# A change to a kernel

A Trainium2 kernel in Tile for eight cores. Each change is traced through the code before it is run; then its result is given, and at the end why.

## The inputs

From the reference program:

~~~python
kernel_name = 'mk_prb_d1_jaxref_r8_5c60a5'
~~~

The reference program's inputs, by name, type and shape, before any split over the cores:

~~~text
L0_attn_x: bfloat16 [16, 256, 128]
L0_attn_Wq: bfloat16 [128, 128]
L0_attn_bq: bfloat16 [128]
L0_attn_Wk: bfloat16 [128, 128]
L0_attn_bk: bfloat16 [128]
L0_attn_Wv: bfloat16 [128, 128]
L0_attn_bv: bfloat16 [128]
L0_attn_Wo: bfloat16 [128, 128]
L0_attn_bo: bfloat16 [128]
L0_attn_R: bfloat16 [8, 8]
L0_ffn_router_w: bfloat16 [8, 128]
L0_ffn_w1: bfloat16 [8, 512, 128]
L0_ffn_b1: bfloat16 [8, 512]
L0_ffn_w2: bfloat16 [8, 128, 512]
L0_ffn_b2: bfloat16 [8, 128]
~~~

## The kernel

This version passes the check below.

~~~python
import math
from concourse import mybir
BF = mybir.dt.bfloat16
F32 = mybir.dt.float32
U32 = mybir.dt.uint32
AF = mybir.ActivationFunctionType
ALU = mybir.AluOpType
AX = mybir.AxisListType
ET = mybir.EngineType
E, NT, C = 8, 4, 128
MESH = ("core_a", "core_b", "hbm")
AG = "R p f -> S p R f"
def input_shard_spec():
    return {
        "L0_attn_x": (MESH, None, None),
        "L0_ffn_w1": (MESH, None, None),
        "L0_ffn_b1": (MESH, None),
        "L0_ffn_w2": (MESH, None, None),
    }
def kernel(tc, ins, outs):
    nc = tc.nc
    with tc.sbuf_pool(name="const", bufs=1) as cp, tc.sbuf_pool(name="work", bufs=1) as wp, \
            tc.sbuf_pool(name="hp", bufs=14) as hp, \
            tc.psum_pool(name="at", bufs=2) as atp, tc.psum_pool(name="hq", bufs=4) as hqp, \
            tc.psum_pool(name="yp", bufs=2) as yp:
        with tc.manual_schedule(engines={ET.PE, ET.Activation, ET.DVE, ET.Pool, ET.SP}):
            body(tc, nc, ins, outs, cp, wp, hp, atp, hqp, yp)
def body(tc, nc, ins, outs, cp, wp, hp, atp, hqp, yp):
    x = ins["L0_attn_x"]
    W = [ins["L0_attn_W" + s] for s in "qkvo"]
    bq, bk, bv, bo = (ins["L0_attn_b" + s] for s in "qkvo")
    R = ins["L0_attn_R"]
    rw = ins["L0_ffn_router_w"]
    w1, b1, w2, b2 = (ins["L0_ffn_" + s] for s in ("w1", "b1", "w2", "b2"))
    out = outs[0]
    D = C - 1
    nc.scalar.preload_act_table_set("natural_log_exp_and_others")
    x_sb = cp.tile([128, NT, C], BF, name="x_sb")
    w1n = cp.tile([128, 4, C], BF, name="w1n")
    w2n = cp.tile([128, 512], BF, name="w2n")
    wn = cp.tile([128, 4, C], BF, name="wn")
    b1n = cp.tile([128, 4], BF, name="b1n")
    rw_sb = cp.tile([E, C], BF, name="rw_sb")
    w1f = cp.tile([128, 4, C], BF, name="w1f")
    wf = cp.tile([128, 3, C], BF, name="wf")
    bG = cp.tile([128, C], BF, name="bG")
    rr = cp.tile([128, 8], BF, name="rr")
    nc.sync.dma_start(out=x_sb[:, 0:2, :], in_=x[0, :, :].rearrange("(p j) c -> p j c", j=2))
    nc.scalar.dma_start(out=w1n[:], in_=w1[0, :, :].rearrange("(p j) c -> p j c", j=4))
    nc.sync.dma_start(out=x_sb[:, 2:4, :], in_=x[1, :, :].rearrange("(j p) c -> p j c", j=2))
    nc.scalar.dma_start(out=b1n[:], in_=b1[0, :].rearrange("(p j) -> p j", j=4))
    nc.sync.dma_start(out=wn[:, 1, :], in_=W[1][:, :])
    nc.scalar.dma_start(out=wn[:, 0, :], in_=W[0][:, :])
    nc.sync.dma_start(out=wn[:, 2, :], in_=W[2][:, :])
    nc.sync.dma_start(out=rw_sb[:], in_=rw[:, :])
    nc.sync.dma_start(out=rr[:], in_=R[:, :].rearrange("(o d) m -> o d m", o=1).broadcast_to([16, 8, 8]))
    nc.sync.dma_start(out=w2n[:], in_=w2[0, :, :])
    nc.sync.dma_start(out=wn[:, 3, :], in_=W[3][:, :])
    ones = cp.tile([128, 128], BF, name="ones")
    nc.vector.memset(ones[:], 1.0)
    ident = cp.tile([128, 128], BF, name="ident")
    nc.gpsimd.affine_select(out=ident[:], in_=ones[:], compare_op=ALU.is_equal, fill=0.0, base=0, pattern=[[-1, 128]], channel_multiplier=1)
    bqkv = cp.tile([128, 3], BF, name="bqkv")
    for k, bb in enumerate((bq, bk, bv)):
        nc.gpsimd.dma_start(out=bqkv[:, k:k + 1], in_=bb[:].rearrange("(p o) -> p o", o=1))
    warm = cp.tile([128, 512], BF, name="warm")
    nc.vector.memset(warm[:], 1.0)
    eps = cp.tile([128, 1], F32, name="eps")
    nc.vector.memset(eps[:], 1e-5)
    eps8 = cp.tile([128, 1], F32, name="eps8")
    nc.vector.memset(eps8[:], 1e-8)
    xn = wp.tile([128, NT, C], BF, name="xn")
    nc.vector.memset(xn[:, :, D:C], 1.0)
    gateb = wp.tile([128, NT, C], BF, name="gateb")
    nc.vector.memset(gateb[:], 0.0)
    nc.vector.memset(gateb[:, :, 32:33], 1.0)
    nc.vector.memset(bG[:], 0.0)
    nc.sync.dma_start(out=bG[0:8, :], in_=b2[:, :])
    nc.sync.dma_start(out=bG[32:33, :], in_=bo[:].rearrange("(o c) -> o c", o=1))
    w1o = wp.tile([128, 512], BF, name="w1o")
    w1a = wp.tile([128, E, 512], BF, name="w1a")
    w2a = wp.tile([128, E, 512], BF, name="w2a")
    every0 = wp.tile([128, 8, 256], BF, name="every0")
    every2 = wp.tile([64, 8, 256], BF, name="every2")
    every3 = wp.tile([64, 8, 256], BF, name="every3")
    with tc.collective(replica_groups=[list(range(8))], shared_outs=[w1a[:], w2a[:], every0[:], every2[:], every3[:]], sems=5) as cc:
        bd = cp.tile([128, 16, 8], BF, name="bd")
        nc.gpsimd.affine_select(out=bd[:], in_=ones[:].rearrange("p (h m) -> p h m", m=8), compare_op=ALU.is_ge, fill=0.0, base=0, pattern=[[-8, 16], [0, 8]], channel_multiplier=1)
        nc.gpsimd.affine_select(out=bd[:], in_=bd[:], compare_op=ALU.is_ge, fill=0.0, base=7, pattern=[[8, 16], [0, 8]], channel_multiplier=-1)
        bdf = bd[:].rearrange("p h m -> p (h m)")
        def warmup(n, cols=512):
            ps = atp.tile([128, 512], F32, name="wps", tag="at")
            for _ in range(n):
                nc.tensor.matmul(ps[:, 0:cols], lhsT=ones[:], rhs=warm[:, 0:cols], start=True, stop=True)
        warmup(4)
        def tr(ps, srcs, at=0):
            for i, s in enumerate(srcs):
                nc.tensor.transpose(ps[:, at + i * 128:at + (i + 1) * 128], s, ident[:])
        def tps(pool, tag):
            return pool.tile([128, 1024], BF, name="tps", tag=tag)
        xT = wp.tile([128, 512], BF, name="xT")
        xnT = wp.tile([128, 512], BF, name="xnT")
        warmup(4, 128)
        psx = tps(hqp, "h")
        tr(psx, [x_sb[:, t, :] for t in range(NT)])
        st = wp.tile([128, NT, 6], F32, name="st")
        mv = wp.tile([128, NT, 2], F32, name="mv")
        rstd = wp.tile([128, NT, 1], F32, name="rstd")
        lnv = wp.tile([128, NT, 1], F32, name="lnv")
        for t in range(2):
            nc.vector.bn_stats(st[:, t, :], x_sb[:, t, :])
        nc.vector.tensor_tensor(w1f[:, 0:2, 0:D], w1n[:, 0:2, D:C].broadcast_to([128, 2, D]), w1n[:, 0:2, 0:D], ALU.subtract)
        nc.vector.tensor_scalar(w1f[:, :, D:C], b1n[:].rearrange("p (j o) -> p j o", o=1), -1.0, None, ALU.mult)
        for j in (2, 3):
            nc.scalar.activation(w1f[:, j, 0:D], w1n[:, j, 0:D], AF.Identity, bias=w1n[:, j, D:C], scale=-1.0)
        ps1 = [tps(hqp, "h"), tps(hqp, "h")]
        for k in range(2):
            tr(ps1[k], [w1f[:, 2 * k + j, :] for j in range(2)])
        nc.scalar.copy(w1o[:, 0:256], ps1[0][:, 0:256])
        warmup(8, 128)
        for t in range(2, 4):
            nc.vector.bn_stats(st[:, t, :], x_sb[:, t, :])
        for t in range(NT):
            nc.vector.bn_aggr(mv[:, t, :], st[:, t, :])
        nc.vector.tensor_copy(w1o[:, 256:512], ps1[1][:, 0:256])
        nc.scalar.activation(lnv[:], mv[:, :, 1:2], AF.Ln, bias=eps[:])
        nc.scalar.activation(rstd[:], lnv[:], AF.Exp, scale=-0.5)
        nc.scalar.copy(xT[:], psx[:, 0:512])
        def gather(k, dst, src, pat=AG):
            inc = cc.remote_dma_broadcast_einops(dst, src, remote_sem=cc.sems[k], repeat=pat, **({} if pat is AG else {"sizes": {"j": 2}}))
            cc.wait_inc(cc.sems[k], inc, acquire=[dst])
        gather(0, w1a[:], w1o[:])
        nc.vector.tensor_tensor(wf[:, :, 0:D], wn[:, 0:3, 0:D], wn[:, 0:3, D:C].broadcast_to([128, 3, D]), ALU.subtract)
        nc.vector.tensor_copy(wf[:, :, D:C], bqkv[:].rearrange("p (k o) -> p k o", o=1))
        for t in range(NT):
            (nc.vector if t < 3 else nc.gpsimd).tensor_scalar(xn[:, t, 0:D], x_sb[:, t, 0:D], mv[:, t, 0:1], rstd[:, t, :], ALU.subtract, ALU.mult)
        bdr = cp.tile([128, 16, 8], BF, name="bdr")
        nc.gpsimd.tensor_mul(bdr[:], bd[:], rr[:].rearrange("p (o m) -> p o m", o=1).broadcast_to([128, 16, 8]))
        bdrf = bdr[:].rearrange("p h m -> p (h m)")
        isq = 1.0 / math.sqrt(8.0)
        wT = cp.tile([128, 392], BF, name="wT")
        ps5 = tps(atp, "at")
        nc.tensor.transpose(ps5[:, 384:392], rw_sb[:], ident[0:8, 0:8])
        tr(ps5, [wf[:, 1, :], wf[:, 0, :], wf[:, 2, :]])
        nc.scalar.copy(wT[:], ps5[:, 0:392])
        wkT, wqT, wvT, rwT = (wT[:, a:b] for a, b in ((0, 128), (128, 256), (256, 384), (384, 392)))
        for b in range(2):
            ps4 = tps(*((atp, "at") if b == 0 else (hqp, "h")))
            tr(ps4, [xn[:, 2 * b, :], xn[:, 2 * b + 1, :]])
            nc.vector.tensor_copy(xnT[:, b * 256:(b + 1) * 256], ps4[:, 0:256])
        w2v = w2n[:].rearrange("c (p j) -> c j p", j=4)
        ps2 = tps(hqp, "h")
        tr(ps2, [w2v[:, j, :] for j in range(4)])
        tr(ps2, [wn[:, 3, :]], 512)
        w2w = wp.tile([128, 640], BF, name="w2w")
        w2o, woT = w2w[:, 0:512], w2w[:, 512:640]
        nc.scalar.copy(w2w[:], ps2[:, 0:640])
        lgs = wp.tile([128, NT + 1, E], F32, name="lgs")
        lg = hqp.tile([128, 512], F32, name="lg", tag="h")
        for t in range(NT):
            nc.tensor.matmul(lg[:, t * 8:t * 8 + 8], lhsT=xT[:, t * 128:(t + 1) * 128], rhs=rwT, start=True, stop=True)
        nc.tensor.matmul(lg[:, 32:40], lhsT=ones[:], rhs=rwT, start=True, stop=True)
        nc.vector.tensor_copy(lgs[:].rearrange("p t e -> p (t e)"), lg[:, 0:40])
        def square(nm, wt):
            ps = atp.tile([128, 512], F32, name="ps" + nm, tag="at")
            nc.tensor.matmul(ps[:], lhsT=wt, rhs=xnT[:], start=True, stop=True)
            t2 = wp.tile([128, 512], BF, name="t2" + nm)
            nc.scalar.activation(t2[:], ps[:], AF.Square, scale=isq)
            return t2
        t2k = square("k", wkT)
        t2q = square("q", wqT)
        wR = cp.tile([128, 2, 128], BF, name="wR")
        wrp = hqp.tile([128, 512], F32, name="wrp", tag="h")
        for k in range(2):
            nc.tensor.matmul(wrp[:, k * 128:(k + 1) * 128], lhsT=wf[:, k, :], rhs=bdrf, start=True, stop=True)
        nc.vector.tensor_scalar(wR[:].rearrange("p a b -> p (a b)"), wrp[:, 0:256], isq, None, ALU.mult)
        bdneg = cp.tile([128, 128], BF, name="bdneg")
        nc.vector.tensor_scalar(bdneg[:], bdf, -0.5, None, ALU.mult)
        vv = wp.tile([128, NT, C], BF, name="vv")
        vps = hqp.tile([128, 512], F32, name="vps", tag="h")
        for t in range(NT):
            sl = slice(t * 128, (t + 1) * 128)
            nc.tensor.matmul(vps[:, sl], lhsT=xnT[:, sl], rhs=wvT, start=True, stop=True)
        gather(1, w2a[:], w2o)
        bc = [128, NT, E]
        lo = wp.tile([128, NT, E], F32, name="lo")
        nc.gpsimd.tensor_tensor(lo[:], lgs[:, NT:NT + 1, :].broadcast_to(bc), mv[:, :, 0:1].broadcast_to(bc), ALU.mult)
        nc.gpsimd.tensor_tensor(lo[:], lgs[:, 0:NT, :], lo[:], ALU.subtract)
        nc.gpsimd.tensor_tensor(lo[:], lo[:], rstd[:].broadcast_to(bc), ALU.mult)
        iota8 = cp.tile([128, NT, 2, E], U32, name="iota8")
        nc.gpsimd.iota(iota8[:].rearrange("p t k e -> p (t k) e"), pattern=[[0, 2 * NT], [1, E]], base=0, channel_multiplier=0)
        top = wp.tile([128, NT, 8], F32, name="top")
        tix = wp.tile([128, NT, 8], U32, name="tix")
        for t in range(NT):
            nc.vector.max(top[:, t, :], lo[:, t, :])
        for t in range(NT):
            nc.vector.max_index(tix[:, t, :], top[:, t, :], lo[:, t, :])
        pe_ = wp.tile([128, NT, E], F32, name="pe_")
        nc.gpsimd.tensor_tensor(pe_[:], lo[:], top[:, :, 0:1].broadcast_to(bc), ALU.subtract)
        nc.vector.tensor_copy(vv[:].rearrange("p t c -> p (t c)"), vps[:])
        msk2 = wp.tile([128, NT, 2, E], F32, name="msk2")
        nc.vector.tensor_tensor(msk2[:], iota8[:], tix[:, :, 0:2].rearrange("p t (k o) -> p t k o", o=1).broadcast_to([128, NT, 2, E]), ALU.is_equal)
        msk = wp.tile([128, NT, E], F32, name="msk")
        nc.gpsimd.tensor_tensor(msk[:], msk2[:, :, 0, :], msk2[:, :, 1, :], ALU.add)
        ak = atp.tile([128, 512], F32, name="ak", tag="at")
        for t in range(NT):
            sl = slice(t * 128, (t + 1) * 128)
            nc.tensor.matmul(ak[:, sl], lhsT=xnT[:, sl], rhs=wR[:, 1, :], start=True, stop=False)
            nc.tensor.matmul(ak[:, sl], lhsT=t2k[:, sl], rhs=bdneg[:], start=False, stop=True)
        kp = wp.tile([128, 512], BF, name="kp")
        nc.scalar.activation(kp[:], ak[:], AF.Exp)
        aq = atp.tile([128, 512], F32, name="aq", tag="at")
        nc.tensor.matmul(aq[:], lhsT=wR[:, 0, :], rhs=xnT[:], start=True, stop=False)
        nc.tensor.matmul(aq[:], lhsT=bdneg[:], rhs=t2q[:], start=False, stop=True)
        qp = wp.tile([128, 512], BF, name="qp")
        nc.scalar.activation(pe_[:], pe_[:], AF.Exp)
        nc.scalar.activation(qp[:], aq[:], AF.Exp)
        hs = {}
        gate = wp.tile([128, NT, E], F32, name="gate")
        xb = wp.tile([128, NT, C], F32, name="xb")
        acc = wp.tile([128, NT, C], F32, name="acc")
        mine = wp.tile([128, NT, C], BF, name="mine")
        units = [(e, t) for e in range(E) for t in (0, 1)] + [(e, 2) for e in range(E)] + [(e, 3) for e in range(E)]
        state = {"h": 0, "y": 0}
        def h_next(eng=None):
            i = state["h"]
            state["h"] += 1
            e, t = units[i]
            ps = hqp.tile([128, 512], F32, name="hps", tag="h")
            for j in range(4):
                js = slice(j * 128, (j + 1) * 128)
                nc.tensor.matmul(ps[:, js], lhsT=w1a[:, e, js], rhs=xnT[:, t * 128:(t + 1) * 128], start=True, stop=True)
            h = hp.tile([128, 512], BF, name="h", tag="hs")
            hs[e, t] = h
            eng = eng or ("v" if i in (10, 14, 18) else "s")
            def evac():
                if eng == "s":
                    nc.scalar.activation(h[:], ps[:], AF.Relu, scale=-1.0)
                else:
                    nc.vector.tensor_scalar(h[:], ps[:], -1.0, 0.0, ALU.mult, ALU.max)
            return evac
        def y_next():
            i = state["y"]
            state["y"] += 1
            e, t = units[i]
            alt = i >= 8 and i % 2
            y = (atp if alt else yp).tile([128, C], F32, name="y", tag="at" if alt else "y")
            h = hs[e, t]
            for j in range(4):
                js = slice(j * 128, (j + 1) * 128)
                nc.tensor.matmul(y[:], lhsT=h[:, js], rhs=w2a[:, e, js], start=(j == 0), stop=(j == 3))
            g = gate[:, t, e:e + 1]
            if e == 0 and t < 2:
                nc.vector.tensor_scalar(acc[:, t, :], y[:], g, None, ALU.mult)
            else:
                src = xb if e == 0 else acc
                dst = mine if e == E - 1 and t >= 2 else acc
                nc.vector.scalar_tensor_tensor(dst[:, t, :], y[:], g, src[:, t, :], ALU.mult, ALU.add)
            tail = out[:, :, :].rearrange("(r b) (h p j) c -> b h p r (j c)", b=2, h=2, j=2)
            if i == 15:
                nc.gpsimd.tensor_tensor(mine[:, 0:2, :], acc[:, 0:2, :], xb[:, 0:2, :], ALU.add)
                gather(2, every0[:], mine[:, 0:2, :].rearrange("p t c -> p (t c)"))
                nc.sync.dma_start(out=out[:, :, :].rearrange("(r b) (p j) c -> b p r (j c)", b=2, j=2)[0], in_=every0[:])
            elif i == 23:
                gather(3, every2[:], mine[:, 2, :], "R (p j) f -> S p R (j f)")
                nc.sync.dma_start(out=tail[1, 0], in_=every2[:])
            elif i == 31:
                gather(4, every3[:], mine[:, 3, :], "R (p j) f -> S p R (j f)")
                nc.sync.dma_start(out=tail[1, 1], in_=every3[:])
        ev = [h_next("s"), h_next("v"), h_next("s")]
        ev[0]()
        ev[1]()
        kvps = hqp.tile([128, 512], F32, name="kvps", tag="h")
        for b in range(2):
            for j in range(2):
                t = b * 2 + j
                nc.tensor.matmul(kvps[:, b * 128:(b + 1) * 128], lhsT=kp[:, t * 128:(t + 1) * 128], rhs=vv[:, t, :], start=(j == 0), stop=(j == 1))
        kvb = wp.tile([128, 2, 128], BF, name="kvb")
        nc.vector.tensor_mul(kvb[:], kvps[:, 0:256].rearrange("p (b f) -> p b f", b=2), bdf.rearrange("p (o f) -> p o f", o=1).broadcast_to([128, 2, 128]))
        zps = atp.tile([128, 512], F32, name="zps", tag="at")
        nc.tensor.matmul(zps[:], lhsT=bdf, rhs=qp[:], start=True, stop=True)
        ev[2]()
        ssum = wp.tile([128, NT], F32, name="ssum")
        den = wp.tile([128, NT, 1], F32, name="den")
        denf = den[:].rearrange("p t o -> p (t o)")
        pm = wp.tile([128, NT, E], F32, name="pm")
        nc.gpsimd.tensor_tensor(pm[:], pe_[:], msk[:], ALU.mult)
        nc.vector.reduce_sum(ssum[:], pe_[:], AX.X)
        nc.vector.reduce_sum(denf, pm[:], AX.X)
        h_next("s")()
        ev4 = h_next("v")
        nc.vector.scalar_tensor_tensor(denf, ssum[:], 1e-9, denf, ALU.mult, ALU.add)
        z = wp.tile([128, 512], F32, name="z")
        nc.scalar.activation(z[:], zps[:], AF.Ln, bias=eps8[:])
        ops = atp.tile([128, 512], F32, name="ops", tag="at")
        for b in range(2):
            nc.tensor.matmul(ops[:, b * 256:(b + 1) * 256], lhsT=kvb[:, b, :], rhs=qp[:, b * 256:(b + 1) * 256], start=True, stop=True)
        nc.vector.reciprocal(den[:], den[:])
        ev4()
        nc.vector.tensor_tensor(gate[:], pm[:], den[:].broadcast_to(bc), ALU.mult)
        nc.gpsimd.tensor_copy(gateb[:, :, 0:8], gate[:])
        h_next("s")()
        nc.scalar.activation(z[:], z[:], AF.Exp, scale=-1.0)
        h_next("s")()
        y_next()
        h_next("v")()
        y_next()
        oT = wp.tile([128, 512], BF, name="oT")
        nc.vector.tensor_mul(oT[:], ops[:], z[:])
        def attention_out():
            G = wp.tile([128, 512], BF, name="G")
            ps6 = tps(atp, "at")
            tr(ps6, [gateb[:, t, :] for t in range(NT)])
            nc.scalar.copy(G[:], ps6[:, 0:512])
            yield
            base = atp.tile([128, 512], F32, name="base", tag="at")
            for t in range(NT):
                sl = slice(t * 128, (t + 1) * 128)
                nc.tensor.matmul(base[:, sl], lhsT=G[:, sl], rhs=bG[:], start=True, stop=False)
                nc.tensor.matmul(base[:, sl], lhsT=oT[:, sl], rhs=woT, start=False, stop=True)
            nc.vector.tensor_tensor(xb[:], base[:].rearrange("p (t c) -> p t c", t=NT), x_sb[:], ALU.add)
            yield
        ao, due = attention_out(), [5, 7]
        while state["y"] < 32:
            lag = state["h"] - state["y"]
            if state["h"] < 32:
                h_next()()
            y_next()
            if due and state["y"] >= due[0]:
                due.pop(0)
                next(ao)
            if lag > 2 and state["y"] < 32 and state["y"] % 2 == 0:
                y_next()
~~~

## The check

Each version is built for the chip and then run in the instruction-level simulator with its race detector on. The run must end, and the outputs must be finite and agree with the reference within bounds. A version can fail by a data race, a semaphore race, a deadlock, NaN or inf, wrong values, a read of memory that it has not written, or a refusal by the build. The simulator fills memory that was never written with NaN and refuses most reads of bytes that still belong to an earlier tile. Tile gives a tile its slot at its first write; tiles of one tag take their slots in the order in which the code first writes them, while other ready work may be reordered; a deadlock over slots is found when the kernel is built.

## Change 1, to the kernel above

~~~diff
--- before.py
+++ after.py
@@ -226,7 +226,7 @@
             i = state["h"]
             state["h"] += 1
             e, t = units[i]
-            ps = hqp.tile([128, 512], F32, name="hps", tag="h")
+            ps = hqp.tile([128, 512], BF, name="hps", tag="h")
             for j in range(4):
                 js = slice(j * 128, (j + 1) * 128)
                 nc.tensor.matmul(ps[:, js], lhsT=w1a[:, e, js], rhs=xnT[:, t * 128:(t + 1) * 128], start=True, stop=True)
~~~

### Trace

1. The diff has one hunk, in `h_next`. `ps = hqp.tile([128, 512], F32, name="hps", tag="h")` becomes a `BF` tile. It touches pool `hqp` (`bufs=4`, PSUM), tag `"h"`, the four `nc.tensor.matmul(ps[:, js], ...)` outputs, and the reads of `ps` in `evac`. Shapes, indices, semaphores and loop counts keep their text.

2. Space and slots. Does the smaller tile move or shrink a slot? An F32 tile of 512 columns is 2048 bytes per partition, one bank. The BF tile is 1024 bytes. Tag `"h"` also carries `lg`, `wrp`, `vps` and `kvps` in F32 (2048 bytes) and `tps` in BF of 1024 columns (2048 bytes). Slots of a tag take the largest size and PSUM pads to one bank, so the four slots stay one bank each. With `atp` at 2 and `yp` at 2, the total is 8 banks, as before.

3. Order of first writes. The `ps` tiles are still first written by the `j = 0` matmul of each `h_next`, and released after `evac` reads them. In the first trips `h_next("s"), h_next("v"), h_next("s")` take three slots, `ev[0]()` and `ev[1]()` release two, and `kvps` comes next. No line of that sequence differs, so the change adds no slot cycle.

4. Addresses written by the loop. For `j = 0`, `js` is 0:128, bytes 0..255; `j = 1` starts at byte 256; `j = 3` covers bytes 768..1023. Each output stays within one bank and starts at a multiple of 4 bytes. With F32 these were 512-byte pieces. Every element `evac` reads is covered by one of the four pieces, so nothing unwritten is read.

5. Accumulation. Each piece has `start=True, stop=True` with K = 128, so no partial sum is added to in PSUM. Bits cleared by the next piece's `start` do not harm the data of the previous piece, because only bits are cleared. A check aimed solely at multi-matmul accumulation would therefore not find a group here.

6. Readers. `nc.scalar.activation(h[:], ps[:], AF.Relu, scale=-1.0)` and `nc.vector.tensor_scalar(h[:], ps[:], -1.0, 0.0, ALU.mult, ALU.max)` now read bf16 from PSUM. The Trainium skill's PSUM page lets ScalarE and VectorE read any dtype there at a multiple of its element size, and the start is aligned. Both outputs, `h`, are bf16 in SBUF. The reads are legal.

7. Writer. Is a bf16 output legal for `nc.tensor.matmul(ps[:, js], lhsT=w1a[:, e, js], rhs=xnT[...], start=True, stop=True)`? The Trainium skill's PSUM page gives TensorE's writes on this chip as fp32 from matmuls, with transposes as the exception, since they write the input dtype uncast. These four instructions are ordinary matmuls: the stationary operand is a weight slice, the moving operand is `xnT`, and no transpose is asked for. A bf16 destination falls outside the rule.

8. Do the other BF tiles in PSUM show a bf16 matmul output to be usual here? `tps` makes `pool.tile([128, 1024], BF, ...)`, and its writers are `tr`, which calls `nc.tensor.transpose(...)`, and the direct `nc.tensor.transpose(ps5[:, 384:392], ...)`. Those are the exception in the rule. Every other plain matmul target, `wps`, `lg`, `ps` in `square`, `wrp`, `vps`, `ak`, `aq`, `kvps`, `zps`, `ops`, `base` and `y`, is F32. After the change `hps` is the only plain matmul target in BF.

9. What would follow if the build let it through? The rounding of the product to bf16 would come before the negation and the Relu. Negation and max with 0 do not alter a bf16 magnitude, and the F32 path rounds to bf16 at `h` in any case. The values would be equal or nearly so, and no NaN or wrong value would follow. The question is thus legality alone. The printed lines do not show the builder's own check of a matmul's output dtype.

10. Weighing. Slots, ordering, coverage and the readers all hold. The one fault is the dtype of the matmul destination, present in all 32 calls of `h_next` and independent of schedule. It would be met when the instruction is built, before any simulation. The forecast is a refusal by the build; the remaining possibility is a builder that accepts the bf16 output, in which case step 9 points to a pass.

Verdict before the run: the build refuses it (chance of passing: 27 in 100).

### Result

The version was refused by the build.

~~~text
AssertionError: matmul output must be fp32 out.dtype=bfloat16
~~~

## Why change 1 failed

Another version passed the same check. Against the failing version (the hunks that bear on the fault; 4 others are left out):

~~~diff
--- before.py
+++ after.py
@@ -226,13 +226,13 @@
             i = state["h"]
             state["h"] += 1
             e, t = units[i]
-            ps = hqp.tile([128, 512], BF, name="hps", tag="h")
+            ps = hqp.tile([128, 512], F32, name="hps", tag="h")
             for j in range(4):
                 js = slice(j * 128, (j + 1) * 128)
                 nc.tensor.matmul(ps[:, js], lhsT=w1a[:, e, js], rhs=xnT[:, t * 128:(t + 1) * 128], start=True, stop=True)
             h = hp.tile([128, 512], BF, name="h", tag="hs")
             hs[e, t] = h
-            eng = eng or ("v" if i in (10, 14, 18) else "s")
+            eng = eng or ("v" if i in (9, 11, 15, 18) else "s")
             def evac():
                 if eng == "s":
                     nc.scalar.activation(h[:], ps[:], AF.Relu, scale=-1.0)
~~~

`ps = hqp.tile([128, 512], BF, name="hps", tag="h")` makes the PSUM tile of the first expert product bf16. The next lines write it with `nc.tensor.matmul(ps[:, js], lhsT=w1a[:, e, js], rhs=xnT[...], start=True, stop=True)`, a plain matmul and not a transpose. The builder stops with `matmul output must be fp32 out.dtype=bfloat16`. The message does not name the tile, but `hps` is the only plain matmul target in `BF`, and the first call that can trip the assertion is likely the `j = 0` matmul of the first `h_next("s")`.

The rule comes from the message. The Trainium skill's PSUM page states the same for trn2: a matmul writes fp32 to PSUM, while a transpose writes its input dtype uncast. That exception covers the other bf16 PSUM tiles, all made by `tps` and written by `nc.tensor.transpose`. The kernel before the change was protected by `F32` on this line.

In the repair, `ps = hqp.tile([128, 512], F32, name="hps", tag="h")` removes the cause and does not silence a check: `h` stays bf16, so the rounding to bf16 happens in `evac`, on the way to SBUF. The other edit in that hunk, which changes the indices given to the Vector engine, has no part in this refusal.

On a chip. The build refuses this version, so no program exists and nothing reaches a chip.

The trace in hindsight. The forecast was right. Step 7 decided it, setting "ordinary matmuls" with a bf16 destination against the PSUM rule; step 8 isolated `hps` by going through the other targets.

Recounted: pieces of 256 bytes ending at 1023, banks 2 + 4 + 2 = 8, and 8 calls of `h_next` before the loop plus 24 in it make 32. The list in step 8 of F32 targets is complete. One sentence of step 9 is loose: max with 0 does turn values below 0 into 0, but it does so in both versions and adds no rounding.

Step 9 admitted that the builder's own check of the output dtype is not printed. The message settles that, and with it the branch in step 10 of a builder that accepts bf16. The claim of step 9 that values would stay nearly equal is not run.

To carry over. When a change alters the dtype of a PSUM tile, look at what writes it: on trn2 a plain matmul must write fp32, and a bf16 PSUM tile is allowed for a transpose of bf16 input.
